# A change to a kernel

A Trainium2 kernel in raw Bass. Each change is traced through the code before it is run; then its result is given, and at the end why.

## The inputs

From the reference program:

~~~python
kernel_name = 'mk_decoder_preln_d2_seqx_r8_129f4d'
~~~

The reference program's inputs, by name, type and shape:

~~~text
x: float32 [8, 128, 256]
ctx_2048: float32 [8, 128, 256]
L0_attn_wq_sem: float32 [256, 1024]
L0_attn_wk_sem: float32 [256, 1024]
L0_attn_wq_geo: float32 [256, 1024]
L0_attn_wk_geo: float32 [256, 1024]
L0_attn_wv: float32 [256, 2048]
L0_attn_wo: float32 [2048, 256]
L0_attn_gate_logit: float32 [16]
L0_ffn_w1: float32 [1024, 256]
L0_ffn_w2: float32 [256, 1024]
L1_attn_Wq: float32 [2048, 256]
L1_attn_Wk: float32 [2048, 256]
L1_attn_Wv: float32 [2048, 256]
L1_attn_Wg: float32 [2048, 256]
L1_attn_Wo: float32 [256, 2048]
L1_attn_Ws1: float32 [16, 256]
L1_attn_Ws2: float32 [1024, 16]
L1_attn_bs2: float32 [1024]
L1_attn_g_norm_weight: float32 [128]
L1_ffn_wq_gate: int32 [704, 256]
L1_ffn_s_gate: float32 [704]
L1_ffn_wq_up: int32 [704, 256]
L1_ffn_s_up: float32 [704]
L1_ffn_wq_down: int32 [256, 704]
L1_ffn_s_down: float32 [256]
~~~

## The kernel

This version passes the check below. Parts that the changes do not touch are left out, as marked.

~~~python
import numpy as np
import concourse.bass as bass
from concourse import mybir
from contextlib import ExitStack
F32 = mybir.dt.float32
F32R = mybir.dt.float32r
BF16 = mybir.dt.bfloat16
I32 = mybir.dt.int32
ALU = mybir.AluOpType
ACT = mybir.ActivationFunctionType
AX = mybir.AxisListType
B, S, D = 8, 128, 256
# ... lines 13 to 15 left out
HN = HB * S
# ... lines 17 to 31 left out
def hold(eng, sem, pair, per, off, k):
    value = after(pair, per, off, k)
    if isinstance(value, int) and value <= 0:
        return
    eng.wait_ge(sem, value)
# ... lines 37 to 48 left out
class Norm:
    def __init__(self, nc, ctx, sb, sem, x, banks, ident):
        self.x, self.banks, self.ident = x, banks, ident
# ... lines 52 to 85 left out
    def tensor(self, pe, r, half):
        for j in range(2 * half, 2 * half + 2):
            pe.wait_ge(self.xn_ready, r * B + 2 * j + 2)
            for kt in range(KT):
                for b in range(2):
                    t = pe.transpose(self.banks[4 + j][:, kt * 256 + b * 128:kt * 256 + (b + 1) * 128],
                                     self.xn[:, 2 * j + b, kt * 128:(kt + 1) * 128], self.ident[:, :])
            t.then_inc(self.turned, 1)
    def scalar(self, act, turns, half):
        for j in range(2 * half, 2 * half + 2):
            act.wait_ge(self.turned, turns * HB + j + 1)
            act.activation(self.hi[:, :, j * 256:(j + 1) * 256],
                           self.banks[4 + j][:, :].rearrange("p (k n) -> p k n", k=KT), ACT.Copy).then_inc(self.hi_ready, 1)
# ... lines 99 to 107 left out
        last = pe.matmul(out, w, x, start=(i == 0), stop=(i == len(passes) - 1))
    return last
def decoder(nc, a, out):
    outer = ExitStack()
    with outer:
# ... lines 113 to 119 left out
        banks = [outer.enter_context(nc.psum_tensor(f"bank{i}", [128, 512], F32)) for i in range(8)]
# ... lines 121 to 123 left out
        ident = sb("ident", [128, 128])
# ... lines 125 to 131 left out
        norm = Norm(nc, outer, sb, sem, x, banks, ident)
# ... lines 133 to 136 left out
        def masks(dve):
            dve.wait_ge(const_in, 6 * 16)
            dve.tensor_copy(ident_h[:, :], ident[:, :]).then_inc(const_ready, 1)
            dve.tensor_copy(mask_h[:, :], mask_f[:, :]).then_inc(const_ready, 1)
            dve.tensor_copy(mask_r[:, :], mask_t[:, :]).then_inc(const_ready, 1)
            dve.tensor_reduce(one_rows[:, :], ident[:, RANK_ROWS:GROUPS * GROUP:GROUP], AX.X, ALU.add).then_inc(const_ready, 1)
# ... lines 143 to 146 left out
        def slot_weights(stack):
            sb = tensors(stack, "a1_")
            C = 2560
            kept.update(w_raw=sb("w_raw", [128, C]), w_hi=sb("w_hi", [128, C], F32R), w_lo=sb("w_lo", [128, C], F32R),
# ... lines 151 to 153 left out
                        gain=sb("gain", [128, 1]), gain_half=sb("gain_half", [128, 1]))
# ... lines 155 to 192 left out
        def semantic_attention(st):
# ... lines 194 to 218 left out
            PROJ, SC, PT, OO = banks[0:4], banks[4:6], banks[6], banks[7]
# ... lines 220 to 247 left out
            with nc.Block() as block:
                @block.sync
                def _(sp):
                    sp.dma_start(x[:, :, :], a["x"].rearrange("b t d -> t b d")).then_inc(x_in, 16)
                    sp.dma_start(w_raw[:, :], a["w0"][0]).then_inc(w_in, 16)
                    for t, n in ((ident, "ident"), (mask_f, "mask"), (mask_t, "mask_t"), (rope0, "rope0"),
# ... lines 254 to 311 left out
                def _(act):
                    def split_high(p, i, ahead=0):
                        act.wait_ge(w_in, (p + ahead) * 16 + 16)
                        hold(act, projected, p, 6, 2 * ahead - 1, (1, 3, 3, 5)[i])
                        act.activation(part(w_hi, i), part(w_raw, i), ACT.Copy).then_inc(hi_done, 1)
# ... lines 317 to 321 left out
                    act.activation(q_scale[64:128, :], logit[64:128, :], ACT.Sigmoid, scale=-1.0).then_inc(g_sig, 1)
                    act.wait_ge(g_sig, 2)
                    act.activation(q_scale8[:, :], q_scale[:, :], ACT.Copy, scale=0.125).then_inc(g_done, 1)
                    act.wait_ge(g_done, 1)
                    def step(p, c, proj, attn, tail, more):
                        if proj and c == 0:
                            hold(act, qk_read, p, 4, -1, 2)
                            act.activation(pair_scale[:, :], q_scale8[:, bass.ds(p * 2, 2)], ACT.Copy).then_inc(scale_done, 1)
# ... lines 330 to 338 left out
                        def copy_turned(e):
                            hold(act, turned, p, 2, c - 1, e)
                            hold(act, mixed, p, 2, c - 2, e)
                            act.activation(probsT[e][:, :], PT[:, :], ACT.Copy).then_inc(turn_evac, 1)
                        def copy_v(j):
                            hold(act, projected, p, 6, c, 4 + j)
                            hold(act, mixed, p, 2, c - 2, 1)
                            act.activation(v[c][:, 2 * j:2 * j + 2, :], proj_bank(c, 4 + j)[:, :].rearrange("p (b n) -> p b n", b=2),
                                           ACT.Copy).then_inc(v_evac, 1)
                        def copy_mixed(e):
                            hold(act, mixed, p, 2, c - 1, e)
                            hold(act, out_lo, p, 2, c - 2, e)
                            act.activation(oT[e][:, :], OO[:, :], ACT.Copy).then_inc(mix_evac, 1)
                            hold(act, mix_evac, p, 2, c - 1, e)
                            act.activation(oT_hi[e][:, :], oT[e][:, :], ACT.Copy).then_inc(out_hi, 1)
                        def swap_halves(e):
# ... lines 355 to 360 left out
                            act.activation(sw[64:96, :], bank[96:128, :], ACT.Copy)
                            act.activation(sw[96:128, :], bank[64:96, :], ACT.Copy).then_inc(halves_swapped, 1)
# ... lines 363 to 389 left out
                    for j in range(B // 2):
                        act.wait_ge(ctx_turned, j + 1)
                        act.activation(ctxT[:, :, j * 256:(j + 1) * 256],
                                       banks[j][:, :].rearrange("p (k n) -> p k n", k=KT), ACT.Copy).then_inc(ctx_evac, 1)
# ... lines 394 to 476 left out
                def _(pe):
                    pe.wait_ge(const_in, 6 * 16)
                    norm.tensor(pe, 0, 0)
                    def step(p, c, proj, attn, tail, more):
                        h = 1 - c
                        def project_qk(k):
                            e, is_k = k // 2, k % 2
                            if c == 0 and k == 0:
                                pe.wait_ge(lo_done, p * 4 + 1)
                            if c == 0 and k == 2:
                                pe.wait_ge(lo_done, p * 4 + 3)
                            if isinstance(p, int) and p == 0 and k == 0:
                                pe.wait_ge(norm.lo_ready, 2 * c + 2)
                            if k < 2:
                                hold(pe, qk_read, p, 4, c - 1, 2 + k)
                            else:
                                hold(pe, v_evac, p, 2, c - 1, k - 2)
                            cols = slice(c * HN, (c + 1) * HN)
                            split_product(pe, proj_bank(c, k)[:, :],
                                          lambda kt: w4(w_hi)[:, kt, e, is_k, :], lambda kt: w4(w_lo)[:, kt, e, is_k, :],
                                          lambda kt: norm.hi[:, kt, cols], lambda kt: norm.lo[:, kt, cols]).then_inc(projected, 1)
# ... lines 498 to 515 left out
                        def turn(e):
                            hold(pe, normed, p, 2, c - 1, e)
                            hold(pe, turn_evac, p, 2, c - 1, e - 1)
                            for b in range(HB):
                                last = pe.transpose(PT[:, b * S:(b + 1) * S], probs[e][:, b, :], ident[:, :])
# ... lines 521 to 549 left out
                        if proj:
                            project_qk(0)
                            project_qk(1)
                        if is_first(p, c):
                            norm.tensor(pe, 0, 1)
                        if attn and not proj:
                            pe.wait_ge(ctx_in, 16)
                            hold(pe, v_evac, p, 2, c - 1, 1)
                            for j in range(B // 2):
                                for kt in range(KT):
                                    for b in range(2):
                                        t = pe.transpose(banks[j][:, kt * 256 + b * 128:kt * 256 + (b + 1) * 128],
                                                         ctx[:, 2 * j + b, kt * 128:(kt + 1) * 128], ident[:, :])
# ... lines 563 to 567 left out
                        if proj:
                            project_qk(2)
                        if tail:
                            project_out(1)
                        if proj:
                            project_qk(3)
# ... lines 574 to 583 left out
        def sigmoid_cross(st):
# ... lines 585 to 589 left out
            SC, OO = banks[4:6], banks[6:8]
# ... lines 591 to 598 left out
            with nc.Block() as block:
# ... lines 600 to 605 left out
                def _(act):
                    for b in range(B):
# ... lines 608 to 610 left out
                        act.activation(gates[b % 2][:, :, :], SC[b % 2][:, :].rearrange("p (k n) -> p k n", k=2),
                                       ACT.Sigmoid, scale=float(S) ** -0.5).then_inc(gated, 1)
# ... lines 613 to 672 left out
        def ternary_ffn(st):
# ... lines 674 to 702 left out
            w_raw, w_hi, w_lo, ws1_f, ws1_hi, ws1_lo, ws2_f, ws2, gain, gain_half = (
                kept[n] for n in ("w_raw", "w_hi", "w_lo", "ws1_f", "ws1_hi", "ws1_lo", "ws2_f", "ws2", "gain", "gain_half"))
            with nc.Block() as block:
# ... lines 706 to 712 left out
                def _(pool):
                    norm.pool(pool, 2, 1)
                    pool.wait_ge(gain_in, 16)
                    pool.tensor_scalar(gain_half[:, :], gain[:, :], 0.5, None, ALU.mult).then_inc(gain_done, 1)
# ... lines 717 to 729 left out
                def _(act):
                    def copy_rows(j):
                        act.wait_ge(x_turned, j + 1)
                        act.activation(xqT[:, :, j * 512:(j + 1) * 512],
                                       XT[j][:, :].bitcast(BF16).rearrange("p (k n) -> p k n", k=KT), ACT.Copy).then_inc(x_evac, 1)
                    copy_rows(0)
                    def step(p, c, begin, quantize, finish, more):
                        if begin:
# ... lines 738 to 740 left out
                            for i in range(2):
                                last = act.activation(hidden[c][:, i * 512:(i + 1) * 512], HH[c][i][:, :],
                                                      ACT.Gelu_apprx_tanh, scale=back_now[c][:, :])
# ... lines 744 to 746 left out
                        if quantize:
                            hold(act, h_turned, p, 1, c - 1, 0)
                            act.activation(hqT[1 - c][:, :, :], HT[1 - c][:, :].bitcast(BF16).rearrange("p (k n) -> p k n", n=S),
                                           ACT.Copy).then_inc(h_evac, 1)
                    over_three(act, B // 2, step)
                    act.wait_ge(side_in, 32)
                    act.activation(ws1_hi[:, :, :], ws1_f[:, :, :], ACT.Copy).then_inc(ws1_hi_done, 1)
                    act.activation(ws2[:, :], ws2_f[:, :], ACT.Copy).then_inc(ws2_hi_done, 1)
                    act.wait_ge(slot_w_in, 16)
                    for i in range(4):
                        act.activation(slot_part(w_hi, i), slot_part(w_raw, i), ACT.Copy).then_inc(slot_hi_done, 1)
# ... lines 758 to 849 left out
        def slot_attention(st):
            sb = tensors(st, "a1_")
            w_raw, w_hi, w_lo, ws1_hi, ws1_lo, ws2, gain_half = (
                kept[n] for n in ("w_raw", "w_hi", "w_lo", "ws1_hi", "ws1_lo", "ws2", "gain_half"))
# ... lines 854 to 879 left out
            og = [sb(f"og{e}", [128, HB, 128]) for e in range(2)]
            ogT = [sb(f"ogT{e}", [128, HN]) for e in range(2)]
# ... lines 882 to 886 left out
            PROJ, AUX, AA, MIX, OO = banks[0:3], banks[3], banks[4:6], banks[6], banks[7]
# ... lines 888 to 905 left out
            es_copied = sem("a1_es")
            es_low = sem("a1_es_low")
            enz_ready = sem("a1_enz")
# ... lines 909 to 918 left out
            out_evac = sem("a1_out_evac")
# ... lines 920 to 931 left out
            with nc.Block() as block:
# ... lines 933 to 940 left out
                def _(pool):
                    norm.pool(pool, 3, 1)
                    def step(p, c, proj, attn, tail, more):
# ... lines 944 to 947 left out
                        def scale_and_gate():
                            hold(pool, factored, p, 1, c - 2, 0)
                            pool.tensor_tensor(og[0][:, :, :], og[0][:, :, :], factor[:, 0, :].unsqueeze(2).to_broadcast([128, HB, 128]),
# ... lines 951 to 953 left out
                            pool.tensor_tensor(og[0][:, :, :], og[0][:, :, :], gate[c][:, :, 0:128], ALU.mult).then_inc(og_ready[0], 1)
                        def output_low(e):
                            hold(pool, out_hi, p, 2, c - 2, e)
                            pool.tensor_tensor(ogT_lo[e][:, :], ogT[e][:, :], ogT_hi[e][:, :].bitcast(F32), ALU.subtract).then_inc(out_lo, 1)
# ... lines 958 to 991 left out
                                    split_low(S_QK1, 1)
                                split_low(S_OUT, 1, count=None if more else 0)
                        if tail and not proj and c == 0:
                            norm.pool(pool, 4, 0)
                        if attn:
                            rms_factor()
                    over_three(pool, PAIRS, step)
                @block.scalar
                def _(act):
                    norm.scalar(act, 1, 0)
                    act.wait_ge(gain_done, 1)
                    def copy_low_rank(c):
                        act.wait_ge(low_rank, c + 1)
                        if c:
                            act.wait_ge(s1_ready, c)
                        act.activation(s1_f[:, :], RANK[c][0:STACK, :], ACT.Identity,
                                       bias=one_rows[0:STACK, :]).then_inc(s1_evac, 1)
                        act.wait_ge(s1_evac, c + 1)
                        act.activation(s1T[:, c * HN:(c + 1) * HN], s1_f[:, :], ACT.Copy).then_inc(s1_hi, 1)
                    copy_low_rank(0)
                    def step(p, c, proj, attn, tail, more):
                        h = 1 - c
                        def split_high(i, ahead=0):
                            act.wait_ge(w_in, (p + ahead) * 16 + 16)
                            hold(act, projected, p, 8, 2 * ahead - 1, (1, 3, 4, 7)[i])
                            act.activation(part(w_hi, i), part(w_raw, i), ACT.Copy).then_inc(hi_done, 1)
                        def swap_halves(k):
                            hold(act, projected, p, 8, c, k)
                            hold(act, rotated, p, 4, c - 1, k)
                            bank, sw = PROJ[k % 3], swapped[k]
                            act.activation(sw[0:64, :], bank[64:128, :], ACT.Copy)
                            act.activation(sw[64:128, :], bank[0:64, :], ACT.Copy).then_inc(halves_swapped, 1)
                        def copy_vg(b):
                            hold(act, projected, p, 8, c, 4 + b)
                            hold(act, o_full, p, 2, c - 2, 1)
                            hold(act, gated, p, 4, c, b - 2)
                            act.activation(v[c][:, b, :], PROJ[(4 + b) % 3][:, 0:256], ACT.Copy)
                            act.activation(tanh[b % 2][:, :], PROJ[(4 + b) % 3][:, 256:512], ACT.Tanh, scale=0.5).then_inc(vg_evac, 1)
                        def exp_slots():
                            hold(act, clipped, p, 1, c, 0)
                            act.activation(esT[c][:, :], esT[c][:, :], ACT.Exp).then_inc(esT_ready, 1)
                        def copy_es():
                            hold(act, slots, p, 3, c, 1)
                            hold(act, ok_full, p, 1, c - 2, 0)
                            act.activation(es[c][:, :, :, :].rearrange("p b e m -> p (b e m)"), AUX[:, :], ACT.Copy).then_inc(es_copied, 1)
                            hold(act, slots, p, 3, c - 1, 2)
                            act.activation(es_hi[:, :], AUX[:, :], ACT.Copy).then_inc(es_copied, 1)
                        def exp_ok():
                            hold(act, ok_chain, p, 3, c - 1, 2)
                            act.activation(ok[:, :, :], ok[:, :, :], ACT.Exp).then_inc(ok_exp, 1)
                        def copy_qzT():
                            hold(act, qz_turned, p, 1, c - 1, 0)
                            hold(act, a_full, p, 4, c - 2, 3)
                            act.activation(qzT[:, :], MIX[:, :], ACT.Copy).then_inc(qz_evac, 1)
                        def copy_out(e):
                            hold(act, o_full, p, 2, c - 1, e)
                            hold(act, out_turned, p, 2, c - 2, e)
                            act.activation(og[e][:, :, :], by_batch(OO[:, :]), ACT.Copy).then_inc(o_copied, 1)
                            hold(act, q_inv, p, 2, c - 1, 1)
                            hold(act, mean_done, p, 1, c - 2, 0)
                            hold(act, o_copied, p, 2, c - 1, e)
                            for b in range(HB):
                                last = act.activation(OO[:, b * 128:(b + 1) * 128], OO[:, b * 128:(b + 1) * 128], ACT.Square,
                                                      scale=qinv[:, b, e:e + 1], accum_out=ssum[:, e, b:b + 1])
# ... lines 1056 to 1062 stand in the diff
                        if proj:
                            exp_slots()
                            swap_halves(0)
                        if attn:
                            exp_ok()
                        if proj:
                            copy_es()
                        if tail:
                            copy_ogT(0)
                        if tail:
# ... lines 1073 to 1082 stand in the diff
                            if c == 1 and more:
                                split_high(S_QK0, 1)
                            if is_first(p, c):
                                norm.scalar(act, 1, 1)
                                copy_low_rank(1)
                            swap_halves(2)
                            swap_halves(3)
                            if c == 1 and more:
                                split_high(S_QK1, 1)
                            copy_vg(0)
                        if attn:
                            copy_out(0)
                        if proj and c == 1:
                            split_high(S_OUT, 1)
                        if proj:
                            copy_vg(1)
                            copy_vg(2)
                        if attn:
                            copy_out(1)
                        if proj:
                            copy_vg(3)
                    over_three(act, PAIRS, step)
                @block.vector
                def _(dve):
                    norm.vector_stats(dve, 3, 1)
                    norm.vector_low(dve, 1, 0)
                    norm.vector_apply(dve, 3, 1)
                    def low_rank_low(c):
                        dve.wait_ge(s1_hi, c + 1)
                        low, cols = slice(2 * GROUP, STACK), slice(c * HN, (c + 1) * HN)
                        dve.tensor_tensor(s1T[low, cols], s1_f[low, :], s1T[low, cols].bitcast(F32), ALU.subtract).then_inc(s1_ready, 1)
                    low_rank_low(0)
                    def pick_weights(pair):
                        dve.tensor_copy(ws2_pair[:, :], ws2[:, bass.ds(pair * 128, 128)]).then_inc(picked, 1)
                    dve.wait_ge(ws2_done, 1)
                    pick_weights(0)
                    def step(p, c, proj, attn, tail, more):
                        h = 1 - c
                        def times_cosine(k):
                            hold(dve, halves_swapped, p, 4, c, k)
                            hold(dve, a_full, p, 4, c - 2, k // 2)
                            dve.tensor_tensor(by_batch(qk[c][k // 2][k % 2][:, :]), by_batch(PROJ[k % 3][:, :]),
                                              rope1[:, 0:1, :].to_broadcast([128, HB, S]), ALU.mult).then_inc(qk_read, 1)
                        def add_sine(k):
                            hold(dve, sine_done, p, 4, c, k)
                            hold(dve, qk_read, p, 4, c, k)
                            dst = qk[c][k // 2][k % 2]
                            dve.tensor_tensor(dst[:, :], dst[:, :], swapped[k][:, :], ALU.add).then_inc(rotated, 1)
                        keep = mask_t[:, :].unsqueeze(1).to_broadcast([128, HB, 128])
                        def causal_scores(e):
                            hold(dve, a_full, p, 4, c, e)
                            hold(dve, ok_full, p, 1, c - 1, 0)
                            dve.scalar_tensor_tensor(out=by_batch(aT[e][:, :]), in0=by_batch(AA[e][:, :]), scalar=128.0 ** -0.5,
                                                     in1=keep, op0=ALU.mult, op1=ALU.mult).then_inc(a_evac, 1)
                        def causal_weights(e):
                            hold(dve, a_full, p, 4, c - 1, 2 + e)
                            hold(dve, o_full, p, 2, c - 2, e)
                            dve.tensor_tensor(by_batch(w2T[e][:, :]), by_batch(AA[e][:, :]), keep, ALU.mult).then_inc(a_evac, 1)
                        def clip():
                            hold(dve, slots, p, 3, c, 0)
                            hold(dve, a_full, p, 4, c - 2, 3)
                            dve.tensor_scalar(esT[c][:, :], AUX[:, :], -CLAMP, CLAMP, ALU.max, ALU.min).then_inc(clipped, 1)
                            if c == 1 and more:
                                pick_weights(p + 1)
                        def low_es():
                            hold(dve, es_copied, p, 2, c, 1)
                            hold(dve, slots, p, 3, c - 1, 2)
                            dve.tensor_tensor(es_lo[:, :], es[c][:, :, :, :].rearrange("p b e m -> p (b e m)"), es_hi[:, :].bitcast(F32),
                                              ALU.subtract).then_inc(es_low, 1)
                        def invert_sum(i):
                            part = slice(2 * i, 2 * i + 2)
                            hold(dve, slots, p, 3, c, 2)
                            hold(dve, qz_ready, p, 1, c - 2, 0)
                            dve.reciprocal(enz[c][:, part].rearrange("p b e m -> p (b e m)"), AUX[:, i * 256:(i + 1) * 256]).then_inc(enz_ready, 1)
                        def shift_ok():
                            hold(dve, ok_full, p, 1, c - 1, 0)
                            hold(dve, qz_ready, p, 1, c - 2, 0)
                            dve.tensor_tensor(ok[:, :, :], groups(MIX[:, :]), enz[h][:, :, :, :].rearrange("p b e m -> p (b e) m"),
                                              ALU.mult).then_inc(ok_chain, 1)
                            hold(dve, ok_chain, p, 3, c - 1, 0)
                            dve.tensor_reduce(okmax[:, :], ok[:, :, :], AX.X, ALU.max).then_inc(ok_chain, 1)
                            hold(dve, ok_chain, p, 3, c - 1, 1)
                            dve.tensor_tensor(ok[:, :, :], ok[:, :, :], okmax[:, :].unsqueeze(2).to_broadcast([128, 2 * HB, M]),
                                              ALU.subtract).then_inc(ok_chain, 1)
                        def sum_slots():
                            hold(dve, ok_exp, p, 1, c - 1, 0)
                            dve.tensor_reduce(qsum[:, :], ok[:, :, :], AX.X, ALU.add).then_inc(q_inv, 1)
                            hold(dve, q_inv, p, 2, c - 1, 0)
                            hold(dve, squared, p, 2, c - 2, 1)
                            hold(dve, factored, p, 1, c - 2, 0)
                            dve.reciprocal(qinv[:, :, :].rearrange("p b e -> p (b e)"), qsum[:, :]).then_inc(q_inv, 1)
                        def silu(b):
                            hold(dve, vg_evac, p, 4, c, b)
                            for e in range(2):
                                hold(dve, og_ready[e], p, 1, c - 2, 0)
                            dve.scalar_tensor_tensor(out=gate[c][:, b, :], in0=tanh[b % 2][:, :], scalar=1.0,
                                                     in1=PROJ[(4 + b) % 3][:, 256:512], op0=ALU.add, op1=ALU.mult).then_inc(gated, 1)
                        def scale_and_gate(e):
                            hold(dve, factored, p, 1, c - 2, 0)
                            hold(dve, gated, p, 4, c - 2, 3)
                            for b in range(HB):
                                last = dve.scalar_tensor_tensor(out=og[e][:, b, :], in0=og[e][:, b, :], scalar=factor[:, e, b:b + 1],
                                                                in1=gate[c][:, b, e * 128:(e + 1) * 128], op0=ALU.mult, op1=ALU.mult)
                            last.then_inc(og_ready[e], 1)
                        def mean():
                            hold(dve, squared, p, 2, c - 1, 1)
                            hold(dve, rms_done, p, 1, c - 2, 0)
                            dve.tensor_scalar(mean_eps[:, :, :], ssum[:, :, :], 1.0 / 128, EPS, ALU.mult, ALU.add).then_inc(mean_done, 1)
                        def residual(j):
                            hold(dve, summed, p, 2, c - 2, j)
                            xs = x[:, HB * c + 2 * j:HB * c + 2 * j + 2, :]
                            dve.tensor_tensor(xs, xs, OO[:, :].rearrange("p (b n) -> p b n", b=2), ALU.add).then_inc(added, 1)
                        if tail and not attn:
                            hold(dve, out_turned, p, 2, c - 3, 1)
                            scale_and_gate(0)
                            scale_and_gate(1)
                        if proj:
                            clip()
                        if attn:
                            shift_ok()
                        if tail and attn:
                            scale_and_gate(1)
                        if proj:
                            low_es()
                            times_cosine(0)
                        if is_first(p, c):
                            norm.vector_low(dve, 1, 1)
# ... lines 1210 to 1217 stand in the diff
                            causal_weights(0)
                        if proj:
                            add_sine(0)
                        if attn:
                            causal_weights(1)
                        if tail:
# ... lines 1224 to 1229 stand in the diff
                            add_sine(1)
                        if attn and not proj:
                            hold(dve, added, p, 2, c - 2, 1)
                            norm.vector_stats(dve, 4, 0)
# ... lines 1234 to 1240 stand in the diff
                            silu(1)
                            silu(2)
                            causal_scores(0)
                            causal_scores(1)
                        if attn and proj:
                            mean()
                        if proj:
                            silu(3)
                    over_three(dve, PAIRS, step)
                @block.tensor
                def _(pe):
                    norm.tensor(pe, 3, 0)
                    def slot_rank(c):
                        pe.wait_ge(norm.lo_ready, HB + 2 * c + 2)
                        if c == 0:
                            pe.wait_ge(ws1_lo_done, 1)
                        cols = slice(c * HN, (c + 1) * HN)
                        split_product(pe, RANK[c][0:STACK, :], lambda kt: ws1_hi[:, kt, :], lambda kt: ws1_lo[:, kt, :],
                                      lambda kt: norm.hi[:, kt, cols], lambda kt: norm.lo[:, kt, cols]).then_inc(low_rank, 1)
                    slot_rank(0)
                    def step(p, c, proj, attn, tail, more):
                        h = 1 - c
                        def project_qk(k):
                            e, is_k = k // 2, k % 2
                            if c == 0 and k == 0:
                                pe.wait_ge(lo_done, p * 4 + 1)
                            if c == 0 and k == 2:
                                pe.wait_ge(lo_done, p * 4 + 2)
                            if k < 2:
                                hold(pe, gated, p, 4, c - 1, 2 + k)
                            elif k == 2:
                                hold(pe, gated, p, 4, c - 1, 1)
                            else:
                                hold(pe, qk_read, p, 4, c, 0)
                            cols = slice(c * HN, (c + 1) * HN)
                            split_product(pe, PROJ[k % 3][:, :],
                                          lambda kt: w4(w_hi)[:, kt, e, is_k, :], lambda kt: w4(w_lo)[:, kt, e, is_k, :],
                                          lambda kt: norm.hi[:, kt, cols], lambda kt: norm.lo[:, kt, cols]).then_inc(projected, 1)
                        def project_vg(b):
                            if c == 0 and b == 0:
                                pe.wait_ge(lo_done, p * 4 + 4)
                            if b < 3:
                                hold(pe, qk_read, p, 4, c, 1 + b)
                            else:
                                hold(pe, gated, p, 4, c, 0)
                            t0 = (c * HB + b) * S
                            split_product(pe, PROJ[(4 + b) % 3][:, :],
                                          lambda kt: norm.hi[:, kt, t0:t0 + S], lambda kt: norm.lo[:, kt, t0:t0 + S],
                                          lambda kt: wvg(w_hi)[:, kt, :], lambda kt: wvg(w_lo)[:, kt, :]).then_inc(projected, 1)
                        def slot_scores():
                            hold(pe, enz_ready, p, 2, c - 1, 1)
                            if isinstance(p, int) and p == 0:
                                pe.wait_ge(s1_ready, c + 1)
                            if c == 0:
                                pe.wait_ge(picked, p + 1)
                            pe.matmul(AUX[:, :], ws2_pair[:, :], s1T[:, c * HN:(c + 1) * HN],
                                      start=True, stop=True).then_inc(slots, 1)
                        def turn_slots():
                            hold(pe, esT_ready, p, 1, c, 0)
                            for b in range(HB):
                                cols = slice(b * S, (b + 1) * S)
                                last = pe.transpose(AUX[:, cols], esT[c][:, cols], ident[:, :])
# ... lines 1303 to 1308 stand in the diff
                            hold(pe, rotated, p, 4, c, 2 * e + 1)
                            hold(pe, a_evac, p, 4, c - 1, 2 + e)
                            for b in range(HB):
                                cols = slice(b * S, (b + 1) * S)
                                last = pe.matmul(AA[e][:, cols], qk[c][e][1][:, cols], qk[c][e][0][:, cols], start=True, stop=True)
                            last.then_inc(a_full, 1)
                        def into_slots():
                            hold(pe, a_evac, p, 4, c - 1, 1)
                            hold(pe, qz_evac, p, 1, c - 2, 0)
                            hold(pe, enz_ready, p, 2, c - 1, 1)
                            for b in range(HB):
                                for e in range(2):
                                    at = (b * 2 + e) * M
                                    last = pe.matmul(MIX[:, at:at + M], aT[e][:, b * S:(b + 1) * S], es[h][:, b, e, :], start=True, stop=True)
# ... lines 1323 to 1329 stand in the diff
                        def out_of_slots(e):
                            hold(pe, qz_evac, p, 1, c - 1, 0)
                            hold(pe, esT_ready, p, 1, c - 1, 0)
                            hold(pe, a_evac, p, 4, c - 1, e)
                            rows = slice(e * M, (e + 1) * M)
                            for b in range(HB):
                                cols = slice(b * S, (b + 1) * S)
                                last = pe.matmul(AA[e][:, cols], esT[h][rows, cols], qzT[rows, cols], start=True, stop=True)
                            last.then_inc(a_full, 1)
                        def mix(e):
                            hold(pe, a_evac, p, 4, c - 1, 2 + e)
                            hold(pe, vg_evac, p, 4, c - 1, 3)
                            if e == 0:
                                hold(pe, added, p, 2, c - 2, 1)
                            else:
                                hold(pe, squared, p, 2, c - 1, 0)
                            for b in range(HB):
                                last = pe.matmul(OO[:, b * 128:(b + 1) * 128], w2T[e][:, b * S:(b + 1) * S],
                                                 v[h][:, b, e * 128:(e + 1) * 128], start=True, stop=True)
# ... lines 1349 to 1362 stand in the diff
                            if c == 0 and j == 0:
                                pe.wait_ge(lo_done, p * 4 + (3 if proj else 1))
                            if j:
                                hold(pe, added, p, 2, c - 2, 0)
                            else:
                                hold(pe, squared, p, 2, c - 2, 1)
                            for b in range(2):
                                t0 = (2 * j + b) * S
                                passes = [(o, w, e) for e in range(2) for o, w in ((ogT_hi, w_hi), (ogT_hi, w_lo), (ogT_lo, w_hi))]
                                for i, (o, w, e) in enumerate(passes):
                                    last = pe.matmul(OO[:, b * 256:(b + 1) * 256], o[e][:, t0:t0 + S], wo(w)[:, e, :],
                                                     start=(i == 0), stop=(i == len(passes) - 1))
                            last.then_inc(summed, 1)
                        if proj:
                            slot_scores()
                        if attn:
                            into_slots()
                        if proj:
                            project_qk(0)
                            turn_slots()
                            project_qk(1)
                        if is_first(p, c):
                            norm.tensor(pe, 3, 1)
                        if tail:
                            turn_out(0)
                        if proj:
                            project_qk(2)
                        if is_first(p, c):
# ... lines 1391 to 1401 stand in the diff
                        if tail:
                            project_out(0)
                        if attn:
                            out_of_slots(1)
                        if tail:
                            project_out(1)
                        if proj:
                            project_vg(0)
                        if attn:
                            mix(0)
                        if proj:
                            project_vg(1)
                            project_vg(2)
                        if attn:
                            mix(1)
                        if proj:
                            scores(0)
                            scores(1)
                            project_vg(3)
                    over_three(pe, PAIRS, step)
        def causal_cross(st):
            sb = tensors(st, "x1_")
            HD = D // H
            GH = 4
            GROUPS = H // GH
            head_rows = sb("head_rows", [128, 8])
            qT_all = sb("qT_all", [128, KT, N])
            qT = [sb(f"qT{i}", [128, KT, S]) for i in range(2)]
            keys = [[sb(f"keys{i}{kt}", [128, 8, S]) for kt in range(KT)] for i in range(2)]
            values = [sb(f"values{i}", [128, H, HD + 1]) for i in range(2)]
            probs = [sb(f"probs{i}", [128, GH, S]) for i in range(GROUPS)]
            gmax = [sb(f"gmax{i}", [128, GH]) for i in range(2)]
            probsT = [sb(f"probsT{i}", [128, GH * S]) for i in range(2)]
            inv = sb("inv", [128, H])
            mixed_n = sb("mixed_n", [128, H, HD])
            QT, SC, PT, OO = banks[4:8], banks[0:4], banks[4:6], banks[6:8]
            rows_in = sem("x1_head_rows_in")
            ones_set = sem("x1_ones_set")
            q_evac = sem("x1_q_evac")
            q_ready = sem("x1_q")
            keys_ready = sem("x1_keys")
            values_ready = sem("x1_values")
            scored = sem("x1_scored")
            maxed = sem("x1_maxed")
            shifted = sem("x1_shifted")
            exped = sem("x1_exped")
            turned = sem("x1_turned")
            turn_evac = sem("x1_turn_evac")
            part_mixed = sem("x1_mixed")
            finish_chain = sem("x1_finish")
            MATRICES = (((0, 1), "gate"), ((B // 2 - 1, 1), "up"))
            def before(o, g, lag):
                return o + (g - lag) // GROUPS, (g - lag) % GROUPS
            def finishes(p, c):
                return not is_first(p, c)
            def lagging(p, c, unit, lag, begin):
                o, g = before(c, unit, lag)
                if (o < c or begin) and (o == c or finishes(p, c)):
                    yield o, g
            def over_batches(eng, step):
                step(0, 0, True)
                step(0, 1, True)
                with eng.Fori(1, B // 2 - 1) as p:
                    step(p, 0, True)
                    step(p, 1, True)
# ... lines 1467 to 1469 left out
            with nc.Block() as block:
# ... lines 1471 to 1517 left out
                def _(act):
                    for j in range(B // 2):
                        act.wait_ge(norm.turned, 2 * HB + j + 1)
                        act.activation(qT_all[:, :, j * 256:(j + 1) * 256], QT[j][:, :].rearrange("p (k n) -> p k n", k=KT),
                                       ACT.Copy, scale=float(HD) ** -0.5).then_inc(q_evac, 1)
                    for i, n in enumerate(("gate", "up")):
                        act.wait_ge(ffn1_shifted, i + 1)
                        act.activation(kept[f"{n}_hi"][:, :, :], kept[f"{n}_f"][:, :, :], ACT.Copy).then_inc(ffn1_hi_done, 1)
                    def step(p, c, begin):
                        for unit in range(GROUPS):
# ... lines 1528 to 1530 left out
                            for o, g in lagging(p, c, unit, 2, begin):
                                hold(act, turned, p, GROUPS, o, g)
                                hold(act, part_mixed, p, GROUPS, *before(o, g, 2))
                                act.activation(probsT[g % 2][:, :], PT[g % 2][:, :], ACT.Copy).then_inc(turn_evac, 1)
# ... lines 1535 to 1578 left out
                def _(pe):
# ... lines 1580 to 1583 left out
                    def step(p, c, begin):
# ... lines 1585 to 1593 left out
                        def turn(o, g):
                            hold(pe, exped, p, GROUPS, o, g)
                            hold(pe, turn_evac, p, GROUPS, *before(o, g, 2))
                            for h in range(GH):
                                t = pe.transpose(PT[g % 2][:, h * S:(h + 1) * S], probs[g][:, h, :], ident[:, :])
# ... lines 1599 to 1617 left out
        def swiglu(st):
# ... lines 1619 to 1624 left out
            PROJ, YY = banks[0:4], banks[4:8]
# ... lines 1626 to 1631 left out
            with nc.Block() as block:
# ... lines 1633 to 1636 left out
                def _(act):
                    norm.scalar(act, 3, 0)
                    for u, (c, m) in enumerate(units):
# ... lines 1640 to 1645 left out
                        act.activation(gate[u % 2][0:r, :], PROJ[2 * (u % 2)][0:r, :], ACT.Silu,
                                       scale=s_in["gate"][0:r, m:m + 1]).then_inc(silu_done, 1)
# ... lines 1648 to 1717 left out
def tables():
    f = np.float32
    ident = np.eye(128, dtype=f)
# ... lines 1721 to 1732 left out
    return {"ident": ident, "mask": mask, "mask_t": mask_t, "rope0": rope0.astype(f), "rope1": rope1.astype(f),
# ... lines 1734 to 1780 left out
~~~

## The check

Each version is built for the chip and then run in the instruction-level simulator with its race detector on. The run must end, and the outputs must be finite and agree with the reference within bounds. A version can fail by a data race, a semaphore race, a deadlock, NaN or inf, wrong values, a read of memory that it has not written, or a refusal by the build. The simulator fills memory that was never written with NaN and refuses most reads of bytes that still belong to an earlier tile. The race detector takes semaphore waits and drains, with what follows from them, as order. Queue order serves between TensorE's matmuls and transposes, except in the row-tile case below; on another engine it does not order a compute instruction's write after an earlier compute instruction's read, whatever the distance. It also counts as data races, when nothing orders them, two engines on one PSUM bank and 32-partition quadrant, reads included; two matmuls from different row tiles of one tiling mode into one bank and quadrant; and two Pool instructions in which different Q7 cores both read or both write the same 16 partitions, the cores being counted from each operand's start partition. A wait on an engine's compute instruction covers its earlier compute instructions. Most reads of SBUF or PSUM bytes last written under another tensor's name are refused, padding included.

## Change 1, to the kernel above

~~~diff
--- before.py
+++ after.py
@@ -1056,7 +1056,7 @@
                             last.then_inc(squared, 1)
                         def copy_ogT(e):
                             hold(act, out_turned, p, 2, c - 2, e)
-                            act.activation(ogT[e][:, :], MIX[:, :], ACT.Copy, scale=gain_half[:, :]).then_inc(out_evac, 1)
+                            act.activation(ogT[e][:, :], (MIX, AUX)[e][:, :], ACT.Copy, scale=gain_half[:, :]).then_inc(out_evac, 1)
                         def output_high(e):
                             hold(act, out_evac, p, 2, c - 2, e)
                             act.activation(ogT_hi[e][:, :], ogT[e][:, :], ACT.Copy).then_inc(out_hi, 1)
@@ -1073,10 +1073,10 @@
                             output_high(0)
                             copy_ogT(1)
                             output_high(1)
+                        if attn:
+                            copy_qzT()
                         if proj:
                             swap_halves(1)
-                        if attn:
-                            copy_qzT()
                         if proj:
                             if c == 0 and not is_first(p, c):
                                 split_high(S_VG)
@@ -1210,8 +1210,8 @@
                             low_rank_low(1)
                         if proj:
                             invert_sum(0)
+                            times_cosine(1)
                             invert_sum(1)
-                            times_cosine(1)
                         if tail:
                             residual(0)
                         if attn:
@@ -1224,6 +1224,7 @@
                             residual(1)
                         if proj:
                             times_cosine(2)
+                            times_cosine(3)
                         if attn:
                             sum_slots()
                         if proj:
@@ -1234,7 +1235,6 @@
                             mean()
                             norm.vector_apply(dve, 4, 0)
                         if proj:
-                            times_cosine(3)
                             add_sine(2)
                             add_sine(3)
                             silu(0)
@@ -1303,6 +1303,7 @@
                             last.then_inc(slots, 1)
                         def running_sum():
                             hold(pe, es_low, p, 1, c, 0)
+                            hold(pe, out_evac, p, 2, c - 2, 1)
                             pe.matmul(AUX[:, :], mask_r[:, :], es_hi[:, :], start=True, stop=False)
                             pe.matmul(AUX[:, :], mask_r[:, :], es_lo[:, :], start=False, stop=True).then_inc(slots, 1)
                         def scores(e):
@@ -1323,7 +1324,7 @@
                             last.then_inc(ok_full, 1)
                         def turn_weights():
                             hold(pe, qz_ready, p, 1, c - 1, 0)
-                            hold(pe, out_evac, p, 2, c - 2, 1)
+                            hold(pe, out_evac, p, 2, c - 2, 0)
                             for b in range(HB):
                                 last = pe.transpose(MIX[:, b * S:(b + 1) * S], qz[:, 2 * b:2 * b + 2, :].rearrange("p e m -> p (e m)"), ident[:, :])
                             last.then_inc(qz_turned, 1)
@@ -1349,14 +1350,18 @@
                             last.then_inc(o_full, 1)
                         def turn_out(e):
                             hold(pe, og_ready[e], p, 1, c - 2, 0)
-                            if e:
-                                hold(pe, out_evac, p, 2, c - 2, 0)
+                            if e and proj:
+                                hold(pe, es_copied, p, 2, c, 1)
+                            elif e and attn:
+                                hold(pe, enz_ready, p, 2, c - 1, 1)
+                            elif e:
+                                hold(pe, out_evac, p, 2, c - 3, 1)
                             else:
                                 hold(pe, qz_evac, p, 1, c - 2, 0)
                                 if attn:
                                     hold(pe, ok_chain, p, 3, c - 1, 0)
                             for b in range(HB):
-                                last = pe.transpose(MIX[:, b * S:(b + 1) * S], og[e][:, b, :], ident[:, :])
+                                last = pe.transpose((MIX, AUX)[e][:, b * S:(b + 1) * S], og[e][:, b, :], ident[:, :])
                             last.then_inc(out_turned, 1)
                         def project_out(j):
                             hold(pe, out_lo, p, 2, c - 2, 1)
@@ -1391,11 +1396,10 @@
                             slot_rank(1)
                         if tail:
                             turn_out(1)
+                        if attn:
+                            turn_weights()
                         if proj:
                             running_sum()
-                        if attn:
-                            turn_weights()
-                        if proj:
                             project_qk(3)
                         if attn:
                             out_of_slots(0)
~~~

### Trace

1. The hunks in order, with unit u = 2p+c; attention works on u-1 and tail on u-2.
 - ACT `copy_ogT(e)`: reads MIX (bank 6) for e=0 and AUX (bank 3) for e=1.
 - ACT order: `copy_qzT()` now precedes `swap_halves(1)`.
 - DVE: `times_cosine(1)` moves between the two `invert_sum` calls.
 - DVE: `times_cosine(3)` moves to directly after `times_cosine(2)`, ahead of `sum_slots` (two hunks).
 - PE `running_sum`: gains a hold on `out_evac` (u-2, 1).
 - PE `turn_weights`: its `out_evac` index goes from 1 to 0.
 - PE `turn_out(1)`: writes AUX; its hold is `es_copied`, `enz_ready` or `out_evac` by phase.
 - PE order: `turn_weights` before `running_sum`.

2. AUX in a full step, PE order: `slot_scores`, `turn_slots`, `turn_out(1)`, `running_sum`. `slot_scores` is read by DVE `clip`, and `turn_slots` holds `esT_ready`, which follows `clipped`. `turn_slots` is read by both ACT copies in `copy_es`. Can `turn_out(1)` overwrite AUX while the second copy still reads? It holds `es_copied, p, 2, c, 1`. Two increments per unit make that 2u+2: 2 at u=0, 6 at u=2. The second copy is the one counted, so both reads are over.

3. Can `running_sum` overwrite the turned outputs early? ACT reads AUX in `copy_ogT(1)` and increments `out_evac`; `running_sum` holds `out_evac, p, 2, c - 2, 1`, which is 2(u-2)+2. At u=0 this is -2 and at u=1 it is 0, so `hold` returns; at u=2 it is 2, exactly the two copies of unit 0. At u=3 it is 4. `copy_ogT(1)` itself holds `out_turned` (u-2,1). DVE then reads AUX in both `invert_sum` calls, and the next `slot_scores` holds `enz_ready` (u-1,1). No overlap of two engines on bank 3 remains in a full step.

4. The drain steps. For attention without projection, u = 2·PAIRS: the last AUX content is `running_sum` of u-1, read by DVE. `turn_out(1)` holds `enz_ready, p, 2, c - 1, 1`, the second reciprocal of that unit. For tail only, u = 2·PAIRS+1: the last content is `turn_out(1)` of the step before, unit u-3. The hold is `out_evac, p, 2, c - 3, 1`, the ACT read of those bytes. Both are the right reader. The body of `over_three` is left out, but the flags in `if tail and not attn` and `if attn and not proj` fit these phases.

5. MIX, in PE order: `into_slots`, `turn_out(0)`, `turn_weights`. `turn_out(0)` holds `qz_evac` (u-2), the previous step's copy, and `ok_chain` (u-1,0), the DVE read of `into_slots`. `turn_weights` must follow ACT's read of `turn_out(0)`: `out_evac, p, 2, c - 2, 0`, value 2(u-2)+1. ACT increments in order 0, 1, so that value means copy 0. Index 1 is no longer needed because the second turn has left MIX. The next `into_slots` holds `qz_evac` (u-2), the evacuation of this bank one step earlier. At tail only, `turn_out(0)` holds that same evacuation. This closes.

6. Legality and written bits. The AUX transposes write four 128-column blocks of fp32 over one 2 KiB bank, the same shape as in MIX. `running_sum` then begins with `start=True` over all 512 columns and accumulates with `start=False` next in the PE queue, so the transpose's bits cannot leak into the sum; the Trainium skill's PSUM page says a first matmul clears the bank's bits and overwrites. ACT reading PSUM with a [128,1] scale is the same form as before.

7. Does the new PE/ACT order close a cycle? PE: ..., `project_qk(2)`, `turn_out(1)`, `turn_weights`, `running_sum`, `project_qk(3)`. ACT: `swap_halves(0)`, `exp_ok`, `copy_es`, `copy_ogT(0)`, `output_high(0)`, `copy_ogT(1)`, `output_high(1)`, `copy_qzT`, `swap_halves(1)`. `turn_out(1)` needs `es_copied`, earlier on ACT than anything it feeds, and `og_ready[1]`, from DVE `scale_and_gate(1)` after `shift_ok`. `copy_es` needs `turn_slots`, earlier on PE. `copy_ogT(1)` needs `turn_out(1)`; `copy_qzT` needs `turn_weights`. All point backward.

8. `turn_weights` needs `qz_ready` (u-1), apparently from Pool. Could Pool reach that work only after something needing `halves_swapped` for k=1, now behind `copy_qzT`? Such an order would close a cycle. The Pool bodies and calls in question are left out, so the place of that product cannot be read. Its visible companions, `ok_exp` and the previous unit's `enz_ready`, are available before `swap_halves(1)`. The printed lines show no cycle, and the question stays open.

9. DVE order: `shift_ok`, `scale_and_gate(1)`, `low_es`, `times_cosine(0)`, `invert_sum(0)`, `times_cosine(1)`, `invert_sum(1)`, `residual(0)`, ... `invert_sum(0)` needs `running_sum`, which needs `es_low` (earlier on DVE), `out_evac` and PE's `turn_weights`. `times_cosine(1)` needs `swap_halves(1)`, behind `copy_qzT`, itself ahead of `running_sum` in PE dependence. No return edge to `invert_sum(1)` exists.

10. `times_cosine(3)` before `sum_slots`: it needs `swap_halves(3)`, which needs `project_qk(3)`, which holds `qk_read` (u,0), already done. ACT reaches `swap_halves(3)` before `copy_out(0)`, whose Square needs `q_inv` from `sum_slots`; nothing ahead of it there needs `sum_slots`. At u=0, ACT passes `copy_low_rank(1)` first: that needs `slot_rank(1)`, placed before `running_sum`, and DVE's low-rank work stands before `invert_sum(0)`. PE's `mix(1)` needs `squared` and comes after `project_qk(3)`. The order closes.

11. Counts after the DVE moves: `qk_read` still rises in k order 0,1,2,3, as does `rotated`. PROJ[0] is overwritten by `project_qk(3)` after `qk_read` 0, and by `project_vg(2)` after `qk_read` 3; PROJ[1] by `project_vg(0)` after `qk_read` 1. Each cosine holds the matching `halves_swapped`, so ACT has also finished reading that bank. `qk[c][1][1]` is written after `a_full` (u-2,1). The earlier cosine adds no hazard.

12. Weighing: no race, stale count or illegal operand was found. The riskiest new access is `turn_out(1)` into AUX between `copy_es` and `running_sum`; it is closed by `hold(pe, es_copied, p, 2, c, 1)` ahead and `hold(pe, out_evac, p, 2, c - 2, 1)` behind. The residual risk is a deadlock through the unseen Pool order. A pass is the forecast.

Verdict before the run: it passes the check (chance of passing: 80 in 100).

### Result

The version passed the check.

## Why change 1 passed

A near version deadlocked:

~~~text
DeadlockException: Deadlock detected!
simulate(): machine quiescent with 18 timeline(s) still parked — deadlock:
  The program has branches, so an instruction said to be still to come may never run.
  Core 0: PE is stuck at I-5046 (Matmult, kernel.py:1362): a1_enz (Sem198) is 32 and must be >= 34. Everything found on this core that adds to it has run; DVE I-3854 (Reciprocal,
~~~

From that version to this one:

~~~diff
--- before.py
+++ after.py
@@ -1353,6 +1353,8 @@
                             if e and proj:
                                 hold(pe, es_copied, p, 2, c, 1)
+                            elif e and attn:
+                                hold(pe, enz_ready, p, 2, c - 1, 1)
                             elif e:
-                                hold(pe, enz_ready, p, 2, c - 1, 1)
+                                hold(pe, out_evac, p, 2, c - 3, 1)
                             else:
                                 hold(pe, qz_evac, p, 1, c - 2, 0)
@@ -1398,6 +1400,6 @@
                             turn_weights()
                         if proj:
+                            running_sum()
                             project_qk(3)
-                            running_sum()
                         if attn:
                             out_of_slots(0)
~~~

The easiest place to break is the last step, where only tail work remains. With units u = 2p+c, `invert_sum` runs only under `if proj:`, giving `enz_ready` two increments per unit. The near version's message says a1_enz stands at 32 with everything found that adds to it already run, so 16 units projected, 0 to 15.

`hold(pe, enz_ready, p, 2, c - 1, 1)` asks for 2(u-1)+2. At u=16, attention without projection, that is 32 and is met. At u=17, tail only, it is 34, which no instruction supplies; the message shows exactly 34 wanted. Counted from the hunk heads, line 1362 of the near version is the transpose in `turn_out`, and only its e=1 arm asks for 34, so the stuck Matmult is the first transpose of `turn_out(1)` in that step.

The passing version keeps that wait under `elif e and attn:` and gives tail-only the line `hold(pe, out_evac, p, 2, c - 3, 1)`. At u=17 it asks for 2(14)+2 = 30: ACT's copy of unit 14 out of AUX in step 16, the last reader of the bank there. The other difference between the two versions, the place of `running_sum()` against `project_qk(3)`, lies under `if proj:` and does not run at u=17. The rule, from the code, is that a wait's target must be reachable in every phase in which the wait runs and must count the bank's last reader or something that follows it, as `esT_ready` follows `clipped`. In full steps `es_copied` (u,1) before `turn_out(1)` and `out_evac` (u-2,1) before `running_sum` do the same job.

On a chip. No chip run of this version is shown, and a pass in the simulator leaves that open.

The trace in hindsight. The forecast was right. Step 4 decided it: it separated the drain phases and matched each arm of `turn_out(1)` to the last reader of AUX, although it did not work out the values 32 and 30 at u=16 and u=17. Step 12 ranked the full-step `es_copied` wait as the riskiest, while the near version's deadlock was in the tail-only arm that step 4 had closed. Step 8 rested on left-out Pool lines, and step 4 on the left-out body of `over_three`; the run settles in the simulator that no Pool cycle closed and that the phases end properly.

To carry over. When a buffer in a software pipeline gains another user, evaluate each new wait in the drain steps too: its count must be one that the stages already finished or still running can reach without passing that wait, and must belong to the buffer's last reader in that phase or to something that follows it.
